# A change to a kernel

A Trainium2 kernel in raw Bass. Each change is traced through the code before it is run; then its result is given, and at the end why.

## The inputs

From the reference program:

~~~python
kernel_name = 'mk_flamingo_gated_d1_seqx_r4_9f9e9b'
~~~

The reference program's inputs, by name, type and shape:

~~~text
x: float32 [4, 1024, 256]
ctx_1024: float32 [4, 154, 256]
g_xattn: float32 [1]
g_ffn: float32 [1]
L0_xattn_Wq: float32 [256, 256]
L0_xattn_bq: float32 [256]
L0_xattn_Wk: float32 [256, 256]
L0_xattn_bk: float32 [256]
L0_xattn_Wv: float32 [256, 256]
L0_xattn_bv: float32 [256]
L0_xattn_Wo: float32 [256, 256]
L0_xattn_bo: float32 [256]
L0_ffn_W1: float32 [256, 1024]
L0_ffn_b1: float32 [1024]
L0_ffn_A1: float32 [3, 256, 8]
L0_ffn_B1: float32 [3, 8, 1024]
L0_ffn_R1: float32 [256, 3]
L0_ffn_W2: float32 [1024, 256]
L0_ffn_b2: float32 [256]
L0_ffn_A2: float32 [3, 1024, 8]
L0_ffn_B2: float32 [3, 8, 256]
L0_ffn_R2: float32 [1024, 3]
~~~

## The kernel

This version passes the check below. Parts that the changes do not touch are left out, as marked.

~~~python
from contextlib import ExitStack
import numpy as np
import concourse.bass as bass
from concourse import mybir
F32 = mybir.dt.float32
F32R = mybir.dt.float32r
ACT = mybir.ActivationFunctionType
ALU = mybir.AluOpType
AX = mybir.AxisListType
B, T, E, S, H = 4, 1024, 256, 154, 16
D = E // H
HID, NE, R = 1024, 3, 8
P = 128
CH = 512
UB = T // CH
TT = CH // P
FT = E // P
HT = HID // P
NG = H // 2
NQ = H // 4
SR = S - P
ZC = 28
NL = NE * R
W2N = E + ZC
# ... lines 25 to 27 left out
EPS = 1e-5
# ... lines 29 to 31 left out
        self.sem, self.per = sem, per
    def at(self, n, k=None):
        return self.per * n + (self.per if k is None else k)
def build(nc, x, ctx_in, wq, wkv, wo, w1, w2, a1, lora, tables, turns, out):
    with ExitStack() as stack:
        def sb(name, shape, dt=F32):
            return stack.enter_context(nc.sbuf_tensor(name, shape, dt))
        def count(name, per):
            return Count(stack.enter_context(nc.semaphore(name)), per)
# ... lines 41 to 43 left out
        xT_hi = sb("xT_hi", [P, FT, CH], F32R)
        xT_lo = sb("xT_lo", [P, FT, CH], F32R)
# ... lines 46 to 53 left out
        probs = sb("probs", [P, 8, CH])
        probs_r = sb("probs_r", [P, NQ, CH])
        q_c, q_s = probs[:, 0:2, :], probs[:, 2:4, :]
        qh = probs[:, 4:6, :].bitcast(F32R)
# ... lines 58 to 63 stand in the diff
        wo_hi, wo_lo = (sb(f"wo_{n}", [P, 2, E], F32R) for n in ("hi", "lo"))
        a1_sb = sb("a1_sb", [P, FT, 32])
        w1_hi, w1_lo = (sb(f"w1_{n}", [P, FT, HID], F32R) for n in ("hi", "lo"))
        w2_hi, w2_lo = (sb(f"w2_{n}", [P, HT, W2N], F32R) for n in ("hi", "lo"))
        lora_sb = sb("lora_sb", [LR, HID + E], F32R)
        km = sb("km", [P, NG, 2, S], F32R)
        kr = sb("kr", [P, NG * (P + 32)], F32R)
        v_sb = sb("v_sb", [P, H, 32])
        vr_sb = sb("vr_sb", [P, 4, 32])
# ... lines 73 to 79 stand in the diff
        turn = sb("turn", [P, UB, 2, CH])
        ident_r = sb("ident_r", [P, P], F32R)
        ln_s = sb("ln_s", [P, 2, TT, 6])
        ln_m = sb("ln_m", [P, 2, TT, 2])
        ln_v = sb("ln_v", [P, 2, TT])
        ln_r = sb("ln_r", [P, 2, TT])
        ln_n = sb("ln_n", [P, 2, TT])
        ln_b = sb("ln_b", [P, 2, TT])
        half = sb("half", [P, TT])
        eps = sb("eps", [P, TT])
# ... lines 90 to 109 left out
        psX = stack.enter_context(nc.psum_tensor("psX", [P, 4, CH], F32))
        psF = stack.enter_context(nc.psum_tensor("psF", [P, 3, CH], F32))
        psO = stack.enter_context(nc.psum_tensor("psO", [P, CH], F32))
        def pv_bank(g):
            return psF[:, g // 2, :] if g % 2 else psO[:, :]
# ... lines 115 to 121 stand in the diff
            if d is LAST:
                return (psX[:, 0, :], psX[:, 1, :], psF[:, 0, :], psF[:, 1, :],
                        psF[:, 2, :], psX[:, 2, :], psX[:, 3, :], psX[:, 0, :])[m]
            return psF[:, (m + 1) % 3, :]
# ... lines 126 to 139 left out
        w_lo = {n: count(f"{n}_lo", 1) for n in w_loaded}
# ... lines 141 to 144 left out
        ln1_stat, ln1_agg = count("ln1_stat", TT), count("ln1_agg", TT)
        ln1_eps, ln1_rstd, ln1_out = count("ln1_eps", 1), count("ln1_rstd", 2), count("ln1_out", TT)
        ln2_stat, ln2_agg = count("ln2_stat", TT), count("ln2_agg", TT)
        ln2_eps, ln2_rstd = count("ln2_eps", 1), count("ln2_rstd", 2)
        ln2_out_a, ln2_out_v = count("ln2_out_a", TT // 2), count("ln2_out_v", TT // 2)
        xb_ready = count("xb_ready", 1)
        xT_ps, xT_lo_s = count("xT_ps", FT), count("xT_lo_s", FT)
        xT_hi_a, xT_hi_v = count("xT_hi_a", 1), count("xT_hi_v", 1)
        x2T_ps, x2T_hi_s, x2T_lo_s = count("x2T_ps", FT), count("x2T_hi_s", FT), count("x2T_lo_s", FT)
        q_ps, q_prod, q_rot = count("q_ps", 2), count("q_prod", 4), count("q_rot", 2)
# ... lines 155 to 160 stand in the diff
        max_ps, max_red = count("max_ps", TT * NG // 2), count("max_red", TT * NG // 2)
        maxT_ps = count("maxT_ps", 2)
# ... lines 163 to 168 left out
        z1_ps, g1_v, g1_e = count("z1_ps", 1), count("g1_v", 9), count("g1_e", 1)
# ... lines 170 to 172 left out
        g2_c, g2_v, g2_e = count("g2_c", TT), count("g2_v", 16), count("g2_e", 2)
# ... lines 174 to 180 left out
        v_ps, v_evac = count("v_ps", 1), count("v_evac", 5)
        x_d = x.rearrange("b (u p k) e -> b u p k e", u=UB, k=TT)
        out_d = out.rearrange("b (u p k) e -> b u p k e", u=UB, k=TT)
        q6, q7 = probs[:, 6, :], probs[:, 7, :]
# ... lines 185 to 191 stand in the diff
        halves = {n: [t[:, :, :].rearrange("p a b -> p (a b)") for t in pair] for n, pair in
                  {"w1": (w1_hi, w1_lo), "wo": (wo_hi, wo_lo), "w2": (w2_hi, w2_lo),
                   "wq": (wq_hi, wq_lo)}.items()}
        halves["w2a"], halves["w2b"] = ([t[:, 0:n_w2] for t in halves["w2"]], [t[:, n_w2:] for t in halves["w2"]])
        halves["lora1"], halves["lora2"] = ([t, t[64:LR, :]] for t in (lora_sb[:, 0:HID], lora_sb[:, HID:HID + E]))
        def low_args(n):
            hi, lo = halves[n]
            if n in ("lora1", "lora2"):
                return dict(out=lo, in0=staged[n][64:LR, :], in1=hi[64:LR, :].bitcast(F32), op=ALU.subtract)
# ... lines 201 to 206 stand in the diff
            return psX[:, 2 + f, 0:CH // 2] if h else psF[:, 1 + f, 0:CH // 2]
        def max_unit(c, i):
# ... lines 209 to 223 left out
        def _(sp):
            sp.dma_start(x_ln[:, :, :], x_d[0, 0]).then_inc(x_loaded.sem, 16)
            def stage(n, src):
                sp.dma_start(staged[n], src).then_inc(w_loaded[n].sem, 16)
            sp.dma_start(wkv_sb[:, :, :], wkv.rearrange("(f p) n -> p f n", p=P)).then_inc(wkv_loaded.sem, 16)
            stage("wq", wq)
            sp.dma_start(tab[:, :], tables).then_inc(tab_loaded.sem, 16)
            sp.dma_start(turn[:, 0], turns[0]).then_inc(turn_loaded.sem, 16)
            stage("w1", w1)
            stage("wo", wo)
            sp.dma_start(a1_sb[:, :, :], a1.rearrange("p (f z) -> p f z", f=FT)).then_inc(a1_loaded.sem, 16)
            stage("lora1", lora[:, 0:HID])
            stage("lora2", lora[:, HID:HID + E])
            def first_rows(h, hi, lo, rows):
                for s in range(2):
                    sp.wait_ge(hi.sem, s + 1)
                    sp.dma_start(q_dst(0, s, part(h)), probs[:, 4 + s, part(h)]).then_inc(rows.sem, 16)
                for s in range(2):
                    sp.wait_ge(lo.sem, s + 1)
                    sp.dma_start(q_dst(1, s, part(h)), probs[:, s, part(h)]).then_inc(rows.sem, 16)
# ... lines 244 to 254 stand in the diff
                else:
                    sp.wait_ge(km_init.sem, 2)
                for t, s, hh in key_parts((0, 2))[0:8 if b else 6]:
                    done = k_low_s if t == 2 else k_high_s
                    sp.wait_ge(done.sem, done.at(b))
                    sp.dma_start(km_dst(t, s, hh), key_src(t, s, hh)).then_inc(k_rows.sem, 16)
            def rows_of_rest_keys(b):
                if b == 0:
                    sp.wait_ge(kr_init.sem, 2)
                for t, s, hh in key_parts(range(3)):
                    sp.dma_start(kr_dst(t, s, hh), key_src(t, s, hh)[:, P:S]).then_inc(kr_rows.sem, 16)
            def rows_of_maxima(c):
                for f in range(2):
                    sp.wait_ge(maxT_s[f].sem, maxT_s[f].at(c))
# ... lines 269 to 271 left out
            sp.wait_ge(q_zero.sem, 1)
# ... lines 273 to 287 left out
        def _(pool):
# ... lines 289 to 296 left out
            nc.gpsimd.memset(zs[:, :, NL:NL + 1].bitcast(F32), 1.0)
            nc.gpsimd.memset(zs[:, :, 64 + NL:65 + NL].bitcast(F32), 1.0).then_inc(const_p.sem, 1)
# ... lines 299 to 309 stand in the diff
                pool.wait_ge(out_s.sem, out_s.at(c, 1))
                nc.gpsimd.tensor_tensor(ln_b[:, which, :], ln_n[:, which, :], ln_r[:, which, :],
                                        ALU.mult).then_inc(out_s.sem, 1)
# ... lines 313 to 317 left out
            def stage_low(n):
                pool.wait_ge(w_hi[n].sem, 1)
                nc.gpsimd.tensor_tensor(**low_args(n)).then_inc(w_lo[n].sem, 1)
# ... lines 321 to 339 stand in the diff
            step(0, 1)
            for b in range(1, B - 1):
                step(b, 0)
# ... lines 343 to 349 stand in the diff
                return nc.scalar.activation(out_ap, in_ap, ACT.Copy, **kw)
            def stage_high(n):
                act.wait_ge(w_loaded[n].sem, 16)
                copy(halves[n][0], staged[n]).then_inc(w_hi[n].sem, 1)
            def heads_high(c, f2):
                act.wait_ge(o_back.sem, o_back.at(c, f2 + 1))
                copy(oT_hi[:, f2, :], o_t[:, f2, 1, :]).then_inc(o_hi.sem, 1)
# ... lines 357 to 359 left out
            def load(b, u, c):
                act.wait_ge(ln1_out.sem, ln1_out.at(c - 1))
                act.dma_start(x_ln[:, :, :], x_d[b, u]).then_inc(x_loaded.sem, 16)
            def reload(b, u, c, full):
                if full:
                    act.wait_ge(stored.sem, stored.at(c - 2))
                else:
                    for n in ("wo", "w2b") if u else ("lora1",):
                        act.wait_ge(w_lo[n].sem, 1)
# ... lines 369 to 390 left out
            def key_constants():
                act.wait_ge(const_p.sem, 2)
                one = [ident_0[:, HR * hh + KM:HR * hh + KM + 1].unsqueeze(2) for hh in range(2)]
                for hh in range(2):
                    copy(km[:, :, hh, :], one[hh].to_broadcast([P, NG, S])).then_inc(km_init.sem, 1)
                act.wait_ge(kr_zero.sem, 1)
                for hh in range(2):
                    rows = slice(HR * hh, HR * hh + HR)
                    copy(rest_blocks(rows), one[hh][rows].to_broadcast([HR, NG, SR])).then_inc(kr_init.sem, 1)
            def key_high(b):
                act.wait_ge(k_rot.sem, k_rot.at(b))
                copy(k_hi[:, :, :], k_c[:, :, :]).then_inc(k_high_s.sem, 1)
# ... lines 403 to 411 left out
                    for t, s, hh in key_parts((2,))[2:4]:
                        act.dma_start(km_dst(t, s, hh), key_src(t, s, hh)).then_inc(k_rows.sem, 16)
# ... lines 414 to 419 stand in the diff
                    copy(qh[:, s, part(h)], q_c[:, s, part(h)]).then_inc(done.sem, 1)
                act.wait_ge(q_zero.sem, 1)
                for s in range(2):
                    act.wait_ge(done.sem, s + 1)
# ... lines 424 to 435 stand in the diff
            def maxima_copy(c):
                act.wait_ge(maxT_ps.sem, maxT_ps.at(c, 1))
                copy(max_f[:, 0, :], psO[0:H // 2, :], scale=-1.0).then_inc(maxT_s[0].sem, 1)
            def gate2_exp(e, pr):
                act.wait_ge(g2_v.sem, g2_v.at(e, 8 * pr + 2))
                nc.scalar.activation(zex[:, 2 * pr:2 * pr + 2], zsh[:, 2 * pr:2 * pr + 2],
                                     ACT.Exp).then_inc(g2_e.sem, 1)
            def gate2_copy(e, pr):
                act.wait_ge(z2T_ps.sem, z2T_ps.at(e, pr + 1))
                copy(zT[:, 256 * pr:256 * pr + 256], psO[0:LR, 0:256]).then_inc(z2T_s.sem, 1)
# ... lines 446 to 448 left out
            def gate1_copy(d):
                act.wait_ge(z1T_ps.sem, z1T_ps.at(d))
                copy(zT[:, :], psO[0:LR, :]).then_inc(z1T_s.sem, 1)
            def step(b, u, first=False, second=False, last=False):
# ... lines 453 to 490 left out
                else:
                    for n in ("w1", "wo", "lora1", "lora2"):
                        stage_high(n)
# ... lines 494 to 499 stand in the diff
                for i, (kind, n) in enumerate(SCORE_STEPS):
                    act.wait_ge(sc_ps.sem, sc_ps.at(c, i + 1))
                    if kind == "rest":
                        dst = probs_r[:, n:n + 2, :]
                    else:
                        dst = probs[:, n % 8:n % 8 + 2, :]
                        if n >= 8:
                            act.wait_ge(pv_ps.sem, pv_ps.at(c, n // 4 - 1))
# ... lines 508 to 514 stand in the diff
                    if i == 5:
                        reload(b, u, c, full)
                    if i == 8 and u == 1 and not last:
# ... lines 518 to 525 left out
            act.dma_start(ctx_0[0:SR, 1, :], ctx_in[0, P:S]).then_inc(ctx_loaded.sem, 16)
# ... lines 527 to 558 left out
            for pr in range(2):
                act.wait_ge(y_out.sem, y_out.at(d, 2 * pr + 2))
                act.dma_start(out_d[B - 1, 1][:, 2 * pr:2 * pr + 2], x1[:, 1, 2 * pr:2 * pr + 2]).then_inc(stored.sem, 16)
            act.wait_ge(stored.sem, stored.at(d) + 16)
        @block.vector
        def _(dve):
            V = nc.vector
            def tile_stats(which, src, stat, tiles):
                for k in tiles:
                    V.bn_stats(ln_s[:, which, k, :], src[:, k, :]).then_inc(stat.sem, 1)
            def maxima_copy(c):
                dve.wait_ge(maxT_ps.sem, maxT_ps.at(c))
                V.tensor_scalar(max_f[:, 1, :], psO[0:H // 2, :], -1.0, None, ALU.mult).then_inc(maxT_s[1].sem, 1)
            def aggregate(which, c, stat, agg):
                dve.wait_ge(stat.sem, stat.at(c))
# ... lines 574 to 579 stand in the diff
                aggregate(0, c, ln1_stat, ln1_agg)
            def normalise2(d, u):
                dve.wait_ge(ln2_rstd.sem, ln2_rstd.at(d, 1))
                if d is not LAST:
                    dve.wait_ge(xT_ps.sem, xT_ps.at(d + 1))
                for k in (2, 3):
                    V.tensor_scalar(xn[:, k, :], x1[:, u, k, :], ln_m[:, 1, k, 0:1], ln_r[:, 1, k:k + 1],
                                    ALU.subtract, ALU.mult).then_inc(ln2_out_v.sem, 1)
            def gates_shift(v, n, i, K):
                nk = K.stop - K.start
                V.tensor_reduce(zmax[:, K], zc[:, K, NL:NL + NE], AX.X, ALU.max).then_inc(v.sem, 1)
                dve.wait_ge(v.sem, v.at(n, i + 1))
                V.tensor_tensor(zsh[:, K], zc[:, K, NL:NL + NE],
                                zmax[:, K].unsqueeze(2).to_broadcast([P, nk, NE]), ALU.subtract).then_inc(v.sem, 1)
            def gates_weigh(v, e, n, i, K, e_done):
                nk = K.stop - K.start
                dve.wait_ge(e.sem, e_done)
                V.reduce_sum(zsum[:, K], zex[:, K], AX.X).then_inc(v.sem, 1)
                dve.wait_ge(v.sem, v.at(n, i + 3))
                V.reciprocal(zrec[:, K], zsum[:, K]).then_inc(v.sem, 1)
                dve.wait_ge(v.sem, v.at(n, i + 4))
                V.scalar_tensor_tensor(out=zw[:, K], in0=zex[:, K], scalar=1.0 / R,
                                       in1=zrec[:, K].unsqueeze(2).to_broadcast([P, nk, NE]),
                                       op0=ALU.mult, op1=ALU.mult).then_inc(v.sem, 1)
                dve.wait_ge(v.sem, v.at(n, i + 5))
                V.tensor_tensor(zg[:, K].rearrange("p k (e r) -> p (k e) r", r=R),
                                zc[:, K, 0:NL].rearrange("p k (e r) -> p k e r", r=R),
                                zw[:, K].unsqueeze(3).to_broadcast([P, nk, NE, R]),
                                ALU.mult).then_inc(v.sem, 1)
                dve.wait_ge(v.sem, v.at(n, i + 6))
                V.tensor_copy(zs[:, K].rearrange("p k (t r) -> p k t r", r=32)[:, :, 0::2, 0:NL],
                              zg[:, K].unsqueeze(2).to_broadcast([P, nk, 2, NL])).then_inc(v.sem, 1)
                dve.wait_ge(v.sem, v.at(n, i + 7))
                V.tensor_tensor(zs[:, K, 32:32 + NL], zg[:, K], zs[:, K, 0:NL].bitcast(F32),
                                ALU.subtract).then_inc(v.sem, 1)
# ... lines 615 to 630 left out
            def first_xT_split(h, ps, hi_a, hi_v, lo):
                dve.wait_ge(ps.sem, 2)
                V.tensor_copy(xT_hi[:, 1, part(h)], first_xT(h, 1)).then_inc(hi_v.sem, 1)
                for f, hi_s in ((1, hi_v), (0, hi_a)):
                    dve.wait_ge(hi_s.sem, 1)
                    V.tensor_tensor(xT_lo[:, f, part(h)], first_xT(h, f), xT_hi[:, f, part(h)].bitcast(F32),
                                    ALU.subtract).then_inc(lo.sem, 1)
            def first_products(h, s, ps, prod):
                dve.wait_ge(turn_loaded.sem, turn_loaded.at(0))
                dve.wait_ge(ps.sem, s + 1)
                for dst, w in ((q_c, s), (q_s, 1 - s)):
                    V.scalar_tensor_tensor(out=dst[:, w, part(h)], in0=psX[:, 2 * h + s, 0:CH // 2],
                                           scalar=bq_c[:, s:s + 1], in1=turn[:, 0, w ^ s, part(h)],
                                           op0=ALU.add, op1=ALU.mult).then_inc(prod.sem, 1)
            def first_turn(h, prod, rot):
                dve.wait_ge(prod.sem, 4)
                for s, op in enumerate((ALU.subtract, ALU.add)):
                    V.tensor_tensor(q_c[:, s, part(h)], q_c[:, s, part(h)], q_s[:, s, part(h)], op).then_inc(rot.sem, 1)
            def first_low(h, hi, lo):
                for s in range(2):
                    dve.wait_ge(hi.sem, s + 1)
                    V.tensor_tensor(ql[:, s, part(h)], q_c[:, s, part(h)], qh[:, s, part(h)].bitcast(F32),
                                    ALU.subtract).then_inc(lo.sem, 1)
            def x2T_low(d, bank=2):
                for f in range(FT):
                    dve.wait_ge(x2T_hi_s.sem, x2T_hi_s.at(d, f + 1))
                    V.tensor_tensor(xT_lo[:, f, :], psX[:, bank + f, :], xT_hi[:, f, :].bitcast(F32),
# ... lines 658 to 685 stand in the diff
                if b == 0:
                    dve.wait_ge(tab_loaded.sem, 16)
                dve.wait_ge(k_ps.sem, k_ps.at(b))
                for s in range(2):
                    for dst, w in ((k_c, s), (k_s, 1 - s)):
                        V.scalar_tensor_tensor(out=dst[:, w, :], in0=key_bank(b)[:, s, :], scalar=bk_c[:, s:s + 1],
                                               in1=turn_k[:, w ^ s, :], op0=ALU.add, op1=ALU.mult).then_inc(k_prod.sem, 1)
# ... lines 693 to 696 left out
            def key_low(b):
                dve.wait_ge(k_high_s.sem, k_high_s.at(b))
                V.tensor_tensor(k_lo[:, :, :], k_c[:, :, :], k_hi[:, :, :].bitcast(F32), ALU.subtract).then_inc(k_low_s.sem, 1)
            def h_low(d, m):
                dve.wait_ge(w1_hi_s.sem, w1_hi_s.at(d, m + 1))
                V.scalar_tensor_tensor(out=h_lo[:, m, :], in0=hidden_bank(d, m), scalar=0.0,
                                       in1=h_hi[:, m, :].bitcast(F32), op0=ALU.max,
                                       op1=ALU.subtract).then_inc(w1_lo_s.sem, 1)
            def reduce_max(c, i):
                half, k, j = max_unit(c, i)
                dve.wait_ge(max_ps.sem, max_ps.at(c, i + 1))
                V.tensor_reduce(max_t[:, k, half, :].rearrange("p (h g) -> p g h", h=2)[:, 2 * j:2 * j + 2, :],
# ... lines 709 to 715 stand in the diff
            def gates2(d, pr):
                dve.wait_ge(g2_c.sem, g2_c.at(d, 3 if d is LAST - 1 and pr == 0 else 2 * pr + 2))
                K = slice(2 * pr, 2 * pr + 2)
                gates_shift(g2_v, d, 8 * pr, K)
                gates_weigh(g2_v, g2_e, d, 8 * pr, K, g2_e.at(d, pr + 1))
            def finish(d, u, k):
                dve.wait_ge(y_ps.sem, y_ps.at(d, k + 1))
                V.scalar_tensor_tensor(out=x1[:, u, k, :], in0=out_bank(d, k)[:, 0:E], scalar=gate[:, 1:2],
                                       in1=x1[:, u, k, :], op0=ALU.mult, op1=ALU.add).then_inc(y_out.sem, 1)
# ... lines 725 to 755 left out
            def step(b, u, first=False, second=False, last=False):
# ... lines 757 to 768 left out
                else:
                    if not second:
                        q_turn(c)
                    head_blocks(d, 2)
                    head_blocks(d, 3)
                    head_norm(d, 1)
# ... lines 775 to 782 stand in the diff
                        q_low(c, (1,))
                if u == 0 and not first:
# ... lines 785 to 787 left out
                if full:
                    copy_z2(e, 0)
                    copy_z2(e, 1)
                    gates2(e, 0)
# ... lines 792 to 797 stand in the diff
                    finish(e, u, 0)
                    finish(e, u, 1)
                if full:
                    copy_z2(e, 2)
# ... lines 802 to 811 left out
                if full:
                    copy_z2(e, 3)
                    gates2(e, 1)
                if first:
# ... lines 816 to 822 stand in the diff
                    gates1_shift(d)
# ... lines 824 to 831 left out
                    for m in range(HT):
                        if m < HT - 1:
                            reduce_max(c, 2 * m + 3)
                        if m == HT - 2:
                            h_low(d, m - 1)
                            maxima_copy(c)
                        if m != HT - 3:
# ... lines 839 to 845 stand in the diff
                if u == 1 and not last:
# ... lines 847 to 855 left out
                if not last and not first:
                    q_products(c + 1, 1 - u)
# ... lines 858 to 863 stand in the diff
                ins = V.memset(vr_sb[32 * j:32 * j + SR, :, DSEL:DSEL + 1], 1.0)
            ins.then_inc(const_v.sem, 1)
            dve.wait_ge(w_hi["wq"].sem, 1)
            V.tensor_tensor(**low_args("wq")).then_inc(w_lo["wq"].sem, 1)
# ... lines 868 to 883 left out
            head_back(d, 1)
# ... lines 885 to 890 stand in the diff
            gates2(e, 0)
            copy_z2(e, 3)
# ... lines 893 to 901 left out
            for m in range(HT):
                h_low(d, m)
# ... lines 904 to 914 stand in the diff
        def _(pe):
            mm = nc.tensor.matmul
# ... lines 917 to 919 left out
            def transpose_x(c, banks, src_s, ps, steady=False):
                pe.wait_ge(src_s.sem, src_s.at(c))
                for f in range(FT):
                    if steady:
                        pe.wait_ge(w1_lo_s.sem, w1_lo_s.at(c - 2, HT - 1 + f))
                    for k in range(TT):
                        ins = nc.tensor.transpose(banks[:, f, tokens(k)], xn[:, k, P * f:P * f + P], ident)
                    ins.then_inc(ps.sem, 1)
# ... lines 928 to 951 left out
                pe.wait_ge(w_lo["wq"].sem, 1)
# ... lines 953 to 964 left out
            def project_q(c):
                pe.wait_ge(xT_hi_a.sem, xT_hi_a.at(c))
                pe.wait_ge(xT_hi_v.sem, xT_hi_v.at(c))
                pe.wait_ge(xT_lo_s.sem, xT_lo_s.at(c))
                for s in range(2):
                    n = 0
                    for a, w in ((xT_hi, wq_hi), (xT_lo, wq_hi), (xT_hi, wq_lo)):
                        for f in range(FT):
# ... lines 973 to 978 stand in the diff
                if second:
                    pe.wait_ge(w_lo["wo"].sem, 1)
# ... lines 981 to 991 left out
            def project_k(b):
                pe.wait_ge(ctxT_s.sem, ctxT_s.at(b))
                for s in range(2):
                    for f in range(FT):
                        ins = mm(key_bank(b)[:, s, :], wkv_sb[:, f, P * s:P * s + P], ctxT[:, f, :],
                                 start=f == 0, stop=f == FT - 1)
                ins.then_inc(k_ps.sem, 1)
            def project_v(b):
# ... lines 1000 to 1010 stand in the diff
                for f in range(FT):
                    pe.wait_ge(done.sem, done.at(d, f + 1))
                    for k in range(TT):
                        z = router_bank(d)[32 * k:32 * k + 32, 0:P]
                        ins = mm(z, a1_sb[:, f, :], a[:, f, tokens(k)].bitcast(F32),
                                 start=first_term and f == 0, stop=not first_term and f == 1)
                return ins
            def router1(d, second=False):
                if second:
                    pe.wait_ge(a1_loaded.sem, 16)
                    for n in ("w1", "w2a", "w2b", "lora1", "lora2"):
                        pe.wait_ge(w_lo[n].sem, 1)
                    pe.wait_ge(pv_t.sem, pv_t.at(d))
                router_part(d, xT_hi, x2T_hi_s, True)
                if d is not LAST:
                    hidden_main(d, 0, second, 0, 2)
                router_part(d, xT_lo, x2T_lo_s, False).then_inc(z1_ps.sem, 1)
# ... lines 1028 to 1033 left out
            def hidden_main(d, m, second=False, first=0, end=6):
# ... lines 1035 to 1046 left out
                ops = [(a, w, f) for a, w in ((xT_hi, w1_hi), (xT_lo, w1_hi), (xT_hi, w1_lo)) for f in range(FT)]
# ... lines 1048 to 1071 left out
            def out_tile(d, k, m0=0, m1=HT):
                if k == 0 and d is not LAST:
                    pe.wait_ge(w1_hi_s.sem, w1_hi_s.at(d))
                    pe.wait_ge(w1_lo_s.sem, w1_lo_s.at(d))
                if k == 3 and m0 == 0 and d is not LAST and d is not LAST - 1:
                    pe.wait_ge(y_out.sem, y_out.at(d, 1))
                cs = slice(0, E if k == 3 and d is LAST else W2N)
                for m in range(m0, m1):
                    if k == 0 and d is LAST:
                        pe.wait_ge(w1_hi_s.sem, w1_hi_s.at(d, m + 1))
                        pe.wait_ge(w1_lo_s.sem, w1_lo_s.at(d, max(m + 1, 2)))
                    for i, (a, w) in enumerate(((h_hi, w2_hi), (h_lo, w2_hi), (h_hi, w2_lo))):
                        ins = mm(out_bank(d, k)[:, cs], a[:, m, tokens(k)], w[:, m, cs],
                                 start=m == 0 and i == 0, stop=m == HT - 1 and i == 2)
                if m1 == HT and not (k == 3 and d is LAST):
                    ins.then_inc(w2_ps.sem, 1)
# ... lines 1088 to 1093 left out
            def lora2_operand(d, pr):
                pe.wait_ge(g2_v.sem, g2_v.at(d, 8 * pr + 8))
                if pr == 1:
                    pe.wait_ge(z2T_s.sem, z2T_s.at(d, 1))
                for j in range(2):
                    ins = nc.tensor.transpose(psO[0:LR, tokens(j)].bitcast(F32R), zs[:, 2 * pr + j, :], ident_r[:, :])
                ins.then_inc(z2T_ps.sem, 1)
# ... lines 1101 to 1140 left out
            def values_rest(c, pair, first, last):
                pe.wait_ge(sc_exp.sem, sc_exp.at(c, 5))
                if pair == 1:
                    pe.wait_ge(pv_t.sem, pv_t.at(c, 1))
                    if not last:
                        pe.wait_ge(xT_lo_s.sem, xT_lo_s.at(c + 1))
# ... lines 1147 to 1151 left out
            def values(c, part, first=False):
                pe.wait_ge(sc_exp.sem, sc_exp.at(c, (3, 6, 8, 10)[part]))
                if part == 0:
# ... lines 1155 to 1160 stand in the diff
                        r = p % 4
                        j = place(r, 2 * (p // 4) + hh)
                        ins = mm(pv_bank(r)[32 * j:32 * j + 32, :], v_sb[:, 4 * r + j, :], probs[:, 2 * (n % 4) + hh, :],
                                 start=part == 0, stop=part > 0)
                ins.then_inc(pv_ps.sem, 1)
            def step(b, u, first=False, second=False, last=False):
# ... lines 1167 to 1181 left out
                if u == 0 and not first:
                    pe.wait_ge(v_evac.sem, v_evac.at(b))
                if full:
# ... lines 1185 to 1187 left out
                    out_tile(e, 2, HT // 2, HT)
                    out_tile(e, 3, 0, HT - 2)
# ... lines 1190 to 1195 stand in the diff
                    if second:
                        pe.wait_ge(q_prod.sem, q_prod.at(c))
# ... lines 1198 to 1212 left out
                    for m in range(2, HT):
# ... lines 1214 to 1222 left out
                        else:
                            hidden_main(d, m, second, 3, 5)
                            max_scores(c, 15)
# ... lines 1226 to 1231 stand in the diff
                scores(c, 2)
                if last:
# ... lines 1234 to 1243 stand in the diff
                scores(c, 4)
                if u == 1 and not last:
                    pe.wait_ge(xT_lo_s.sem, xT_lo_s.at(c + 1, 1))
# ... lines 1247 to 1258 left out
                if last:
                    out_tile(LAST - 1, 2, 5, 8)
                values(c, 2)
                if not last and not first:
# ... lines 1263 to 1270 stand in the diff
            project_k(0)
            first_transposes(0, fx_ps)
            first_transposes(1, xT_ps)
# ... lines 1274 to 1286 left out
            out_tile(e, 1, 3, HT)
            out_tile(e, 3)
            lora2_operand(e, 0)
# ... lines 1290 to 1298 stand in the diff
            hidden_main(d, 3)
            for m in range(4, HT):
                hidden_lora(d, m - 4)
                hidden_main(d, m)
            for m in range(4, HT):
# ... lines 1304 to 1316 stand in the diff
MAIN_PAIRS = (0, 1, 4, 5, 2, 3, 6, 7)
LAST = B * UB - 1
# ... lines 1319 to 1339 left out
def kernel(**inputs):
# ... lines 1341 to 1349 left out
    wq = i["L0_xattn_Wq"].T[:, perm_q].reshape(FT, P, E).transpose(1, 0, 2).reshape(P, -1)
    wkv = _np.concatenate([i["L0_xattn_Wk"].T[:, perm_q], i["L0_xattn_Wv"].T[:, perm_v]], 1)
    wo = i["L0_xattn_Wo"].T[perm_v].reshape(2, 2, 4, D, E).transpose(2, 1, 3, 0, 4).reshape(P, -1)
    w1 = i["L0_ffn_W1"].reshape(FT, P, HID).transpose(1, 0, 2).reshape(P, -1)
# ... lines 1354 to 1381 left out
~~~

## The check

Each version is built for the chip and then run in the instruction-level simulator with its race detector on. The run must end, and the outputs must be finite and agree with the reference within bounds. A version can fail by a data race, a semaphore race, a deadlock, NaN or inf, wrong values, a read of memory that it has not written, or a refusal by the build. The simulator fills memory that was never written with NaN and refuses most reads of bytes that still belong to an earlier tile.

## Change 1, to the kernel above

~~~diff
--- before.py
+++ after.py
@@ -58,6 +58,7 @@
         ql = q_c.bitcast(F32R)
         zT = sb("zT", [LR, CH], F32R)
         h_hi = sb("h_hi", [P, HT, CH], F32R)
+        x_raw = probs_r[:, 0:2, :]
         h_lo = sb("h_lo", [P, HT, CH], F32R)
         wq_hi, wq_lo = (sb(f"wq_{n}", [P, FT, E], F32R) for n in ("hi", "lo"))
         wkv_sb = sb("wkv_sb", [P, FT, 2 * E])
@@ -73,7 +74,7 @@
         k_c, k_s = sb("k_c", [P, 2, S]), sb("k_s", [P, 2, S])
         k_hi, k_lo = sb("k_hi", [P, 2, S], F32R), sb("k_lo", [P, 2, S], F32R)
         zero = sb("zero", [2 * NG, CH], F32R)
-        w2_raw = sb("w2_raw", [P, (HT - 1) * W2N])
+        w2_raw = sb("w2_raw", [P, 4 * CH])
         ctx_sb = sb("ctx_sb", [P, 2, E])
         ctxT = sb("ctxT", [P, FT, S])
         tab = sb("tab", [P, tables.shape[1]])
@@ -115,7 +116,9 @@
         def key_bank(b):
             return (psF[:, 2, 0:2 * S] if b else psO[:, 0:2 * S]).rearrange("p (a s) -> p a s", a=2)
         def q_bank(c, s):
-            return psX[:, s + 2 if c else s, :]
+            return psF[:, s + 1, :] if c == 1 else psX[:, s + 2, :]
+        def v_bank(b):
+            return psF[:, 2 if b else 0, :]
         def router_bank(d):
             return psX[:, 3 if d is LAST else 1, :]
         def hidden_bank(d, m):
@@ -155,6 +158,7 @@
         q_zero = count("q_zero", 1)
         q_hi, q_lo, q_rows = count("q_hi", 2), count("q_lo", 2), count("q_rows", 112)
         fx_ps, fx_hi_a, fx_hi_v, fx_lo = (count(f"fx_{n}", per) for n, per in (("ps", FT), ("hi_a", 1), ("hi_v", 1), ("lo", FT)))
+        x_raw_s = count("x_raw_s", FT)
         fq_ps, fq_prod, fq_rot = count("fq_ps", 2), count("fq_prod", 4), count("fq_rot", 2)
         fq_hi, fq_lo, fq_rows = count("fq_hi", 2), count("fq_lo", 2), count("fq_rows", 96)
         turn_loaded = count("turn_loaded", 16)
@@ -185,7 +189,7 @@
         flat_h = heads_t[:, :, :, :].rearrange("p a b c -> p (a b c)")
         x1_0, x1_1 = (x1[:, u, :, :].rearrange("p k e -> p (k e)") for u in range(UB))
         n_w2 = (HT - 1) * W2N
-        staged = {"wq": q6, "wo": x1_1[:, 0:2 * E], "w1": flat_h, "w2a": w2_raw[:, :],
+        staged = {"wq": q6, "wo": x1_1[:, 0:2 * E], "w1": flat_h, "w2a": w2_raw[:, 0:n_w2],
                   "w2b": x1_1[:, 2 * E:2 * E + W2N], "lora1": x1_0[0:LR, :], "lora2": q7[0:LR, 256:256 + E]}
         ident_0 = q7[:, 128:256]
         ctx_0 = probs_r[:, 3, :].rearrange("p (a e) -> p a e", a=2)
@@ -201,6 +205,10 @@
             return dict(out=lo, in0=staged[n], in1=hi.bitcast(F32), op=ALU.subtract)
         def q_dst(t, s, cs=slice(0, CH)):
             return qT[2 * t + s::8, :, cs].bitcast(F32)
+        w2_rows = w2_raw[:, :].rearrange("p (a t) -> p a t", t=CH)
+        second_q = (w2_rows[:, 0:2, :], w2_rows[:, 2:4, :], h_hi[:, 0:2, :])
+        def query(c):
+            return second_q if c == 1 else (q_c, q_s, qh)
         def part(h):
             return slice(CH // 2 * h, CH // 2 * h + CH // 2)
         def first_xT(h, f):
@@ -244,11 +252,11 @@
             def rows_of_queries(c):
                 for s in range(2):
                     sp.wait_ge(q_hi.sem, q_hi.at(c, s + 1))
-                    sp.dma_start(q_dst(0, s), probs[:, 4 + s, :]).then_inc(q_rows.sem, 16)
+                    sp.dma_start(q_dst(0, s), query(c)[2][:, s, :].bitcast(F32)).then_inc(q_rows.sem, 16)
                 sp.dma_start(qT[KM::HR, :, :].bitcast(F32), zero[:, :].bitcast(F32)).then_inc(q_rows.sem, 16)
                 for s in range(2):
                     sp.wait_ge(q_lo.sem, q_lo.at(c, s + 1))
-                    sp.dma_start(q_dst(1, s), probs[:, s, :]).then_inc(q_rows.sem, 16)
+                    sp.dma_start(q_dst(1, s), query(c)[0][:, s, :]).then_inc(q_rows.sem, 16)
             def rows_of_keys(b):
                 if b:
                     sp.wait_ge(sc_ps.sem, sc_ps.at(2 * b - 1))
@@ -299,11 +307,12 @@
             nc.gpsimd.memset(kr[:, :].bitcast(F32), 0.0).then_inc(kr_zero.sem, 1)
             nc.gpsimd.memset(v_sb[:, :, :], 0.0)
             nc.gpsimd.memset(vr_sb[:, :, :], 0.0).then_inc(v_zero.sem, 1)
-            def rstd(which, agg, eps_s, out_s, c):
-                pool.wait_ge(agg.sem, agg.at(c))
-                nc.gpsimd.tensor_tensor(ln_v[:, which, :], ln_m[:, which, :, 1], eps[:, :], ALU.add)
-                nc.gpsimd.tensor_scalar(ln_n[:, which, :], ln_m[:, which, :, 0], -1.0, None,
-                                        ALU.mult).then_inc(eps_s.sem, 1)
+            def rstd(which, agg, eps_s, out_s, c, ready=False):
+                if not ready:
+                    pool.wait_ge(agg.sem, agg.at(c))
+                    nc.gpsimd.tensor_tensor(ln_v[:, which, :], ln_m[:, which, :, 1], eps[:, :], ALU.add)
+                    nc.gpsimd.tensor_scalar(ln_n[:, which, :], ln_m[:, which, :, 0], -1.0, None,
+                                            ALU.mult).then_inc(eps_s.sem, 1)
                 pool.wait_ge(eps_s.sem, eps_s.at(c))
                 nc.gpsimd.tensor_tensor(ln_r[:, which, :], ln_v[:, which, :], half[:, :],
                                         ALU.pow).then_inc(out_s.sem, 1)
@@ -321,19 +330,25 @@
             def step(b, u, first=False, last=False):
                 c = 2 * b + u
                 if not first:
-                    rstd(1, ln2_agg, ln2_eps, ln2_rstd, c - 1)
+                    rstd(1, ln2_agg, ln2_eps, ln2_rstd, c - 1, c == 1)
                 if not last:
                     rstd(0, ln1_agg, ln1_eps, ln1_rstd, c + 1)
                 if first:
                     pool.wait_ge(q_lo.sem, q_lo.at(0))
-                    for n in ("w1", "wo", "lora1", "lora2"):
+                    stage_low("w1")
+                    for f in range(FT):
+                        pool.wait_ge(x_raw_s.sem, f + 1)
+                        nc.gpsimd.tensor_tensor(xT_lo[:, f, :], x_raw[:, f, :], xT_hi[:, f, :].bitcast(F32),
+                                                ALU.subtract).then_inc(xT_lo_s.sem, 1)
+                    pool.wait_ge(xT_lo_s.sem, xT_lo_s.at(1))
+                    for n in ("lora1", "wo", "lora2"):
                         stage_low(n)
                         pool.wait_ge(w_lo[n].sem, 1)
                     stage_low("w2a")
                     stage_low("w2b")
                     pool.wait_ge(gbo_ready.sem, 1)
                 residual_base(b, u)
-            rstd(0, ln1_agg, ln1_eps, ln1_rstd, 0)
+            rstd(0, ln1_agg, ln1_eps, ln1_rstd, 0, True)
             nc.gpsimd.memset(zero[:, :].bitcast(F32), 0.0)
             nc.gpsimd.memset(qT[:, :, :].bitcast(F32), 0.0).then_inc(q_zero.sem, 1)
             step(0, 0, first=True)
@@ -343,7 +358,7 @@
                 step(b, 1)
             step(B - 1, 0)
             step(B - 1, 1, last=True)
-            rstd(1, ln2_agg, ln2_eps, ln2_rstd, 2 * B - 1)
+            rstd(1, ln2_agg, ln2_eps, ln2_rstd, 2 * B - 1, True)
         @block.scalar
         def _(act):
             def copy(out_ap, in_ap, **kw):
@@ -414,6 +429,12 @@
             def first_xT_high(h, ps, done):
                 act.wait_ge(ps.sem, 1)
                 copy(xT_hi[:, 0, part(h)], first_xT(h, 0)).then_inc(done.sem, 1)
+            def second_xT():
+                act.wait_ge(xT_ps.sem, xT_ps.at(1))
+                copy(xT_hi[:, 0, :], psF[:, 1, :]).then_inc(xT_hi_a.sem, 1)
+                copy(xT_hi[:, 1, :], psF[:, 2, :]).then_inc(xT_hi_v.sem, 1)
+                for f in range(FT):
+                    copy(x_raw[:, f, :], psF[:, 1 + f, :]).then_inc(x_raw_s.sem, 1)
             def first_q_high(h, rot, done, rows):
                 for s in range(2):
                     act.wait_ge(rot.sem, s + 1)
@@ -424,12 +445,13 @@
                     act.dma_start(q_dst(2, s, part(h)), probs[:, 4 + s, part(h)]).then_inc(rows.sem, 16)
             def q_high(c):
                 act.wait_ge(pv_ps.sem, pv_ps.at(c - 1))
+                src, _, dst = query(c)
                 for s in range(2):
                     act.wait_ge(q_rot.sem, q_rot.at(c, s + 1))
-                    copy(qh[:, s, :], q_c[:, s, :]).then_inc(q_hi.sem, 1)
+                    copy(dst[:, s, :], src[:, s, :]).then_inc(q_hi.sem, 1)
                 for s in range(2):
                     act.wait_ge(q_hi.sem, q_hi.at(c, s + 1))
-                    act.dma_start(q_dst(2, s), probs[:, 4 + s, :]).then_inc(q_rows.sem, 16)
+                    act.dma_start(q_dst(2, s), dst[:, s, :].bitcast(F32)).then_inc(q_rows.sem, 16)
             def relu(d, m):
                 act.wait_ge(w1_ps.sem, w1_ps.at(d, m + 1))
                 nc.scalar.activation(h_hi[:, m, :], hidden_bank(d, m), ACT.Relu).then_inc(w1_hi_s.sem, 1)
@@ -494,6 +516,7 @@
                     normalise(0, x_ln, c + 1, ln1_rstd, ln1_out, (xT_ps, c))
                     act.wait_ge(tab_loaded.sem, 16)
                     nc.scalar.activation(gate[:, :], g_b, ACT.Tanh).then_inc(gate_ready.sem, 1)
+                    second_xT()
                     for n in ("w2a", "w2b"):
                         stage_high(n)
                     maxima_copy(c)
@@ -508,7 +531,7 @@
                         elif first and n == 6:
                             act.wait_ge(w_lo["lora2"].sem, 1)
                     nc.scalar.activation(dst, psX[:, 2 * (1 - i % 2):2 * (1 - i % 2) + 2, :], ACT.Exp).then_inc(sc_exp.sem, 1)
-                    if i == 2 and not last:
+                    if i == 2 and not last and not first:
                         xT_high(c + 1)
                         if u == 1:
                             ctx_copy(b + 1)
@@ -574,6 +597,10 @@
                 V.memset(pace[:, :], 0.0)
                 for k in range(TT):
                     V.bn_aggr(ln_m[:, which, k, :], ln_s[:, which, k, :]).then_inc(agg.sem, 1)
+            def variance(which, agg, eps_s, c):
+                dve.wait_ge(agg.sem, agg.at(c))
+                V.tensor_scalar(ln_v[:, which, :], ln_m[:, which, :, 1], EPS, None, ALU.add)
+                V.tensor_scalar(ln_n[:, which, :], ln_m[:, which, :, 0], -1.0, None, ALU.mult).then_inc(eps_s.sem, 1)
             def ln1_stats(c):
                 dve.wait_ge(x_loaded.sem, x_loaded.at(c))
                 tile_stats(0, x_ln, ln1_stat, range(TT))
@@ -658,28 +685,32 @@
                                     ALU.subtract).then_inc(x2T_lo_s.sem, 1)
             def q_products(c, u):
                 dve.wait_ge(turn_loaded.sem, turn_loaded.at(u))
+                cos, sin, _ = query(c)
                 for s in range(2):
                     dve.wait_ge(q_ps.sem, q_ps.at(c, s + 1))
-                    for dst, w in ((q_c, s), (q_s, 1 - s)):
+                    for dst, w in ((cos, s), (sin, 1 - s)):
                         V.scalar_tensor_tensor(out=dst[:, w, :], in0=q_bank(c, s), scalar=bq_c[:, s:s + 1],
                                                in1=turn[:, u, w ^ s, :], op0=ALU.add, op1=ALU.mult).then_inc(q_prod.sem, 1)
             def q_turn(c):
                 dve.wait_ge(q_prod.sem, q_prod.at(c))
+                cos, sin, _ = query(c)
                 for s, op in enumerate((ALU.subtract, ALU.add)):
-                    V.tensor_tensor(q_c[:, s, :], q_c[:, s, :], q_s[:, s, :], op).then_inc(q_rot.sem, 1)
+                    V.tensor_tensor(cos[:, s, :], cos[:, s, :], sin[:, s, :], op).then_inc(q_rot.sem, 1)
             def q_low(c, parts=range(2)):
+                src, _, high = query(c)
                 for s in parts:
                     dve.wait_ge(q_hi.sem, q_hi.at(c, s + 1))
-                    V.tensor_tensor(ql[:, s, :], q_c[:, s, :], qh[:, s, :].bitcast(F32), ALU.subtract).then_inc(q_lo.sem, 1)
+                    V.tensor_tensor(src[:, s, :].bitcast(F32R), src[:, s, :], high[:, s, :].bitcast(F32),
+                                    ALU.subtract).then_inc(q_lo.sem, 1)
             def values_bias(b):
                 dve.wait_ge(v_ps.sem, v_ps.at(b))
-                V.tensor_tensor(v_sb[:, :, 0:D], psF[:, 2, 0:E].rearrange("p (h d) -> p h d", d=D),
+                V.tensor_tensor(v_sb[:, :, 0:D], v_bank(b)[:, 0:E].rearrange("p (h d) -> p h d", d=D),
                                 bv_b.rearrange("p (h d) -> p h d", d=D), ALU.add).then_inc(v_evac.sem, 1)
                 for j in range(4):
                     q = slice(32 * j, 32 * j + SR)
                     own = slice(4 * D * j, 4 * D * j + 4 * D)
                     V.tensor_tensor(vr_sb[q, :, 0:D],
-                                    psF[q, 2, E:E + 4 * D].rearrange("p (j d) -> p j d", d=D),
+                                    v_bank(b)[q, E:E + 4 * D].rearrange("p (j d) -> p j d", d=D),
                                     bv_b[q, own].rearrange("p (j d) -> p j d", d=D),
                                     ALU.add).then_inc(v_evac.sem, 1)
             def key_products(b):
@@ -709,7 +740,7 @@
                                 psX[:, 2 * j:2 * j + 2, 0:2 * S].rearrange("p g (h s) -> p g h s", h=2),
                                 AX.X, ALU.max).then_inc(max_red.sem, 1)
             def copy_z2(d, k):
-                n = (2, 3, 1, 4)[k] if d is LAST - 1 else (1, 2, 4, 3)[k] if d is LAST else k + 1
+                n = (2, 3, 1, 4)[k] if d is LAST - 1 else k + 1
                 dve.wait_ge(w2_ps.sem, w2_ps.at(d, n))
                 z = psX[:, 2, 0:ZC] if d is LAST and k == 3 else out_bank(d, k)[:, E:W2N]
                 V.tensor_copy(zc[:, k, 0:ZC], z).then_inc(g2_c.sem, 1)
@@ -775,8 +806,6 @@
                     head_back(d, 1)
                     if second:
                         head_low(d, 1)
-                        q_products(c, u)
-                        q_turn(c)
                     else:
                         q_low(c, (0,))
                         head_low(d, 1)
@@ -792,6 +821,8 @@
                 if not first:
                     residual(d, 1 - u)
                     ln2_stats(d, 1 - u)
+                if second:
+                    variance(1, ln2_agg, ln2_eps, d)
                 if second:
                     q_low(c)
                 if full:
@@ -816,7 +847,10 @@
                     for i in range(16):
                         reduce_max(c, i)
                     maxima_copy(c)
+                    dve.wait_ge(w_lo["w2a"].sem, 1)
+                    q_products(1, 1)
                     values_bias(b)
+                    q_turn(1)
                     dve.wait_ge(gate_ready.sem, 1)
                     V.tensor_scalar(bo_b, bo_b, gate[:, 0:1], None, ALU.mult).then_inc(gbo_ready.sem, 1)
                 else:
@@ -839,7 +873,7 @@
                             h_low(d, m)
                         if m < HT - 2:
                             reduce_max(c, 2 * m + 4)
-                if not last:
+                if not last and not first:
                     xT_split(c + 1)
                 if first:
                     dve.wait_ge(w_lo["w1"].sem, 1)
@@ -858,6 +892,7 @@
             dve.wait_ge(const_p.sem, 5)
             V.tensor_copy(ident_r[:, :], ident_0).then_inc(const_v.sem, 1)
             ln1_stats(0)
+            variance(0, ln1_agg, ln1_eps, 0)
             dve.wait_ge(v_zero.sem, 1)
             V.memset(v_sb[:, :, DSEL:DSEL + 1], 1.0)
             for j in range(4):
@@ -885,6 +920,7 @@
             head_low(d, 1)
             residual(d, 1)
             ln2_stats(d, 1)
+            variance(1, ln2_agg, ln2_eps, d)
             copy_z2(e, 2)
             copy_z2(e, 0)
             copy_z2(e, 1)
@@ -904,11 +940,14 @@
             copy_z2(d, 0)
             copy_z2(d, 1)
             gates2(d, 0)
+            copy_z2(d, 2)
             copy_z2(d, 3)
+            K = slice(2, 4)
+            dve.wait_ge(g2_c.sem, g2_c.at(d))
+            gates_shift(g2_v, d, 8, K)
             finish(d, 1, 0)
+            gates_weigh(g2_v, g2_e, d, 8, K, g2_e.at(d))
             finish(d, 1, 1)
-            copy_z2(d, 2)
-            gates2(d, 1)
             finish(d, 1, 2)
             finish(d, 1, 3)
         @block.tensor
@@ -973,6 +1012,18 @@
                             ins = mm(q_bank(c, s), w[:, f, P * s:P * s + P], a[:, f, :], start=n == 0, stop=n == 5)
                             n += 1
                     ins.then_inc(q_ps.sem, 1)
+            def second_project_q(first, end):
+                if first == 0:
+                    pe.wait_ge(x_raw_s.sem, FT)
+                ops = [(s, xT_hi, w, f) for s in range(2) for w in (wq_hi, wq_lo) for f in range(FT)]
+                ops += [(s, xT_lo, wq_hi, f) for s in range(2) for f in range(FT)]
+                for n in range(first, end):
+                    s, a, w, f = ops[n]
+                    if n == 8:
+                        pe.wait_ge(xT_lo_s.sem, xT_lo_s.at(1))
+                    ins = mm(q_bank(1, s), w[:, f, P * s:P * s + P], a[:, f, :], start=n in (0, 4), stop=n in (9, 11))
+                    if n in (9, 11):
+                        ins.then_inc(q_ps.sem, 1)
             def project_out(d, c, second):
                 if c is not None and not second:
                     pe.wait_ge(q_prod.sem, q_prod.at(c))
@@ -1000,11 +1051,11 @@
                 if b:
                     pe.wait_ge(k_prod.sem, k_prod.at(b))
                 for f in range(FT):
-                    mm(psF[:, 2, 0:E], ctxT[:, f, 0:P], wkv_sb[:, f, E:2 * E], start=f == 0, stop=f == FT - 1)
+                    mm(v_bank(b)[:, 0:E], ctxT[:, f, 0:P], wkv_sb[:, f, E:2 * E], start=f == 0, stop=f == FT - 1)
                 for f in range(FT):
                     for j in range(4):
                         o = E + 4 * D * j
-                        ins = mm(psF[32 * j:32 * j + SR, 2, E:E + 4 * D], ctxT[:, f, P:S], wkv_sb[:, f, o:o + 4 * D],
+                        ins = mm(v_bank(b)[32 * j:32 * j + SR, E:E + 4 * D], ctxT[:, f, P:S], wkv_sb[:, f, o:o + 4 * D],
                                  start=f == 0, stop=f == FT - 1)
                 ins.then_inc(v_ps.sem, 1)
             def router_part(d, a, done, first_term):
@@ -1155,6 +1206,8 @@
                     pe.wait_ge(maxT_s[1].sem, maxT_s[1].at(c))
                     if first:
                         pe.wait_ge(const_v.sem, 2)
+                        pe.wait_ge(v_evac.sem, v_evac.at(0))
+                        pe.wait_ge(q_prod.sem, q_prod.at(1))
                 for n in (2 * part, 2 * part + 1):
                     p = MAIN_PAIRS[n]
                     for hh in range(2):
@@ -1190,6 +1243,10 @@
                 if first:
                     for i in range(16):
                         max_scores(c, i)
+                        if i == 4:
+                            transpose_x(1, psF[:, 1:3, :], ln1_out, xT_ps)
+                        if i >= 8:
+                            second_project_q(i - 8, i - 7)
                         if i == 13:
                             max_transposed(c, 0, first)
                 else:
@@ -1226,6 +1283,8 @@
                             hidden_main(d, m, second, 5)
                         hidden_lora(d, m - 1)
                     hidden_lora(d, 7)
+                if first:
+                    second_project_q(8, 12)
                 scores(c, 0)
                 max_transposed(c, 1, first)
                 scores(c, 1)
@@ -1234,10 +1293,8 @@
                     pe.wait_ge(w1_hi_s.sem, w1_hi_s.at(d))
                     pe.wait_ge(w1_lo_s.sem, w1_lo_s.at(d))
                     out_tile(LAST - 1, 2, 0, 3)
-                else:
-                    if first:
-                        pe.wait_ge(v_evac.sem, v_evac.at(b))
-                    transpose_x(c + 1, psF[:, 1:3, :], ln1_out, xT_ps, not first)
+                elif not first:
+                    transpose_x(c + 1, psF[:, 1:3, :], ln1_out, xT_ps, True)
                 if u == 1 and not last:
                     ctx_transposed(b + 1, ctx_sb)
                 scores(c, 3)
@@ -1263,8 +1320,6 @@
                     pe.wait_ge(sc_exp.sem, sc_exp.at(c, 9))
                     project_q(c + 1)
                 values(c, 3)
-                if first:
-                    project_q(c + 1)
             pe.wait_ge(const_v.sem, 1)
             ctx_transposed(0, ctx_0)
             pe.wait_ge(wkv_loaded.sem, 16)
@@ -1290,9 +1345,10 @@
             pe.wait_ge(x1_s.sem, x1_s.at(d))
             transpose_x2(d, 0)
             out_lora(e, 0)
+            router_part(d, xT_hi, x2T_hi_s, True)
             lora2_operand(e, 1)
-            router1(d)
             out_lora(e, 1)
+            router_part(d, xT_lo, x2T_lo_s, False).then_inc(z1_ps.sem, 1)
             for m in range(3):
                 hidden_main(d, m)
             lora1_operand(d)
@@ -1304,13 +1360,14 @@
                 hidden_lora(d, m)
             out_tile(d, 0)
             out_tile(d, 1)
+            out_tile(d, 2, 0, HT - 2)
+            lora2_operand(d, 0)
+            out_tile(d, 2, HT - 2, HT)
             last_routes()
-            lora2_operand(d, 0)
-            out_tile(d, 2, 0, HT // 2)
             out_lora(d, 0)
-            out_tile(d, 2, HT // 2, HT)
-            out_tile(d, 3)
+            out_tile(d, 3, 0, HT - 2)
             lora2_operand(d, 1)
+            out_tile(d, 3, HT - 2, HT)
             out_lora(d, 1)
 SCORE_STEPS = [("main", 0), ("rest", 0), ("main", 2), ("main", 4), ("rest", 2), ("main", 6),
                ("main", 8), ("main", 10), ("main", 12), ("main", 14)]
~~~

### Trace

**Step 1. Hunks in order.**
- `x_raw = probs_r[:, 0:2, :]`. `w2_raw` grows to 4*512 = 2048 columns.
- `q_bank(1, s)` moves to psF[s+1]; `v_bank(0)` is psF[0].
- New `x_raw_s` (FT = 2). `staged["w2a"]` is sliced. `query(1)` = w2_raw rows 0:2, rows 2:4, and h_hi[:, 0:2].
- SP `rows_of_queries` reads `query(c)`.
- Pool: `rstd` gets `ready`; Pool writes chunk 1's xT_lo; low-half order becomes w1, xT_lo, lora1, wo, lora2, w2a, w2b.
- ACT: `second_xT`, `q_high` through `query`, no `xT_high` in the first step.
- DVE: `variance`, q functions through `query`, `values_bias` through `v_bank`, `copy_z2` counts, chunk 1 products moved to the first step, new tail order.
- PE: `second_project_q`, `transpose_x(1)` at i == 4, new waits in `values`, new tail order.

**Step 2. Transposes of chunk 1.** PE at i == 4 waits `ln1_out.at(1)` = 8. Could this wait depend on something later than i == 4? ACT's `normalise(0, x_ln, c + 1, ...)` stands before ACT's `maxima_copy(c)`. The old kernel needed that copy for the maxima rows, ahead of DVE's `maxima_copy`. DVE's sixteen `reduce_max` and its `maxima_copy` are contiguous, so the statistics of chunk 1 already had to precede the reduce loop. Pool's `rstd(0, ..., c + 1)` precedes `if first`. No cycle is visible here.

Banks: psF[1:3] last held `first_xT(0, f)`, consumed before the first projection ends. V of batch 0 formerly sat in psF[2] and now sits in psF[0], so the transpose does not touch it.

**Step 3. Split of chunk 1.** ACT waits `xT_ps.at(1)` = 4, writes xT_hi[0], xT_hi[1], then x_raw[0], x_raw[1]. Is xT_hi still being read by the chunk 0 projection? The transposes are later PE instructions, and matmuls complete in program order. Pool waits `x_raw_s` >= 1, then >= 2; ACT is a strict FIFO and the high copies precede both. Pool first waited `q_lo.at(0)` = 2, which follows the chunk 0 projection, so the xT_lo overwrite is safe. Pool reads SBUF only, as the Trainium skill's PSUM page requires; that explains x_raw.

**Step 4. x_raw against the exponentials.** The exp of ("rest", 0), i = 1, writes probs_r[:, 0:2]. Can it overtake Pool's reads? It waits `sc_ps.at(0, 2)`. PE runs `second_project_q(8, 12)` before `scores(c, 0)`, and n == 8 waits `xT_lo_s.at(1)` = 4, Pool's second completion. That wait orders it. `ctx_0` is slot 3, outside x_raw.

**Step 5. Projection by hand.** ops 0..3 are s = 0 with xT_hi (hi f0, f1, lo f0, f1); 4..7 are s = 1; 8, 9 are s = 0 with xT_lo; 10, 11 are s = 1. Starts 0 and 4, stops 9 and 11: six terms per bank, one start each, separate banks psF[1] and psF[2]. i = 8 runs n = 0, i = 15 runs n = 7. n = 0 waits `x_raw_s` = 2, after all ACT reads of these banks. q_ps goes 2 to 3 to 4, as `q_ps.at(1, 1)` and `at(1, 2)` ask.

**Step 6. Products.** DVE waits `w_lo["w2a"]`, and Pool's low step itself waited for ACT's high step, so both readers of w2_raw are done. The chain ACT `second_xT`, `stage_high("w2a")`, Pool low needs nothing from DVE beyond the reduces. The load of turns[1] is in omitted lines; its issue point cannot be judged. `q_prod` reaches 8 = `at(1)`, then `q_turn(1)`.

Do values overwrite banks still in use? `pv_bank(1)` is psF[0] and `pv_bank(3)` is psF[1]. `values` part 0 now waits `v_evac.at(0)` = 5 and `q_prod.at(1)` = 8. `values_rest` needs sc_exp 5 against part 0's 3, and its `start` lines are omitted; the printed split (`start=part == 0`) is consistent with part 0 first.

**Step 7. h_hi[:, 0:2] as the high query.** ACT writes it in `q_high(1)`; readers are DVE `q_low(1)`, two SP DMAs and two ACT DMAs. `relu(0, 0)` overwrites slot 0. DVE reader: `second` runs ln2_stats, variance, q_low(1) consecutively, so `x2T_low(0)`, which needs that rstd, is later on DVE. The router and hidden terms with xT_lo wait on it, so w1_ps 1 follows q_low.

DMA readers: does anything wait on q_rows before `relu`? The max scores of chunk 1 need these rows. `max_scores(c, 15)` falls at m = 7, with `hidden_lora(d, m - 1)` after it. DVE reduces unit 3 before `h_low(d, 0)`. At two units per m, units 0 to 3 fall by m = 2, before `hidden_lora(d, 0)`. The deciding lines, the placement of unit 0 and the q_rows wait, are omitted. This access is the one least proven.

**Step 8. Other chunk 1 hazards.** SP's low rows read w2_raw, and no printed line writes it again. `q_high` keeps the `pv_ps.at(c - 1)` wait, so qT is not overwritten under chunk 0's scores. From c = 2 `query` returns the old buffers and `q_bank` the old psX banks. `q_products(2, 0)` in step 1 is unchanged.

**Step 9. Variance on DVE.** `agg` is waited on, then ln_v and ln_n are written and eps_s rises. Pool with `ready` waits eps_s. Counts: ln1_eps 1 by DVE, the rest by Pool. ln2_eps 1 by DVE for d = 0 (Pool's `c == 1` gives d = 0), 2..7 by Pool, 8 by DVE. DVE's last increment follows the use of Pool's previous rstd, so the increments are ordered. For xT_lo_s the order is DVE 2, Pool 4, then DVE; transposes and splits separate them.

**Step 10. Tail.** w2_ps order becomes tile 0, tile 1, tile 2, then `last_routes`: `n = k + 1` matches, with k = 3 served by psX[2]. Could finish(0) stall? It needs `out_lora(d, 0)`, hence g2_v 8 and ACT's copy. If ACT runs exp(1) first, that needs g2_v 10, which `gates_shift` gives beforehand. `gates_weigh` then reaches 16 before PE's `lora2_operand(d, 1)` needs it. Tile 3 holds 6 + 2 terms, one start and one stop.

For `LAST`, router_part(hi) moves ahead of `lora2_operand(e, 1)` into psX[3]. The old code already wrote that bank before `out_lora(e, 1)`. `out_bank` is omitted, so whether the g2_v 16 wait once protected psX[3] is not decidable.

**Step 11. Space and order of weights.** w2_raw grows by 60 columns, 240 bytes per partition; the total cannot be formed. `reload` waits wo and w2b by name or lora1, so swapping wo and lora1 takes nothing away.

**Step 12. Forecast.** No printed line leads to a failure. The riskiest access is `relu(0, 0)` over h_hi[:, 0] while row DMAs may still read it. The max-score rows ahead of the first `hidden_lora` most likely close it, and DVE's side is closed by `q_low` preceding `x2T_low`. Next come psX[3] in the tail and the unseen load of turns[1]. A pass is expected; if not, a data race.

Verdict before the run: it passes the check (chance of passing: 77 in 100).

### Result

The version passed the check. It also gave the right result on a Trainium2 chip.

## Why change 1 passed

A near version failed with a data race:

~~~text
RaceCondition: Serialization hazard (Pool instruction with Q7 core 4 reading SBUF partitions 64-79 then Pool instruction with Q7 core 0 reading SBUF partitions 64-79): the earlier instruction is Pool instruction #26 and engine Pool is only synchronized with Pool instructions through #23 when the current instruction issues; two Q7 cores both reading, or both writing, the same 16 SBUF partitions at the same time can corrupt data and hang the Pool engine (seen on trn2 hardware). Make the Pool engine wait for the earlier instruction's completion before it issues the current one.
Earlier instruction:
[cut]
~~~

From that version to this one:

~~~diff
--- before.py
+++ after.py
@@ -206,6 +206,6 @@
         def q_dst(t, s, cs=slice(0, CH)):
             return qT[2 * t + s::8, :, cs].bitcast(F32)
-        second = w2_raw[:, :].rearrange("p (a t) -> p a t", t=CH)
-        second_q = (second[:, 0:2, :], second[:, 2:4, :], h_hi[:, 0:2, :])
+        w2_rows = w2_raw[:, :].rearrange("p (a t) -> p a t", t=CH)
+        second_q = (w2_rows[:, 0:2, :], w2_rows[:, 2:4, :], h_hi[:, 0:2, :])
         def query(c):
             return second_q if c == 1 else (q_c, q_s, qh)
@@ -341,4 +341,5 @@
                         nc.gpsimd.tensor_tensor(xT_lo[:, f, :], x_raw[:, f, :], xT_hi[:, f, :].bitcast(F32),
                                                 ALU.subtract).then_inc(xT_lo_s.sem, 1)
+                    pool.wait_ge(xT_lo_s.sem, xT_lo_s.at(1))
                     for n in ("lora1", "wo", "lora2"):
                         stage_low(n)
~~~

The easiest place to break is Pool's first step. The two `xT_lo` subtractions read all 128 partitions from partition 0, so Q7 core 4 reads partitions 64-79. The next Pool operation is `stage_low("lora1")`, whose operands are `staged[n][64:LR, :]` and `hi[64:LR, :]`. Cores are counted from the operand's start, so core 0 reads partitions 64-79.

`pool.wait_ge(xT_lo_s.sem, xT_lo_s.at(1))` keeps them apart. `xT_lo_s` stands at 2 after chunk 0, the two subtractions raise it to 4, and 4 is what the wait asks.

The near version lacked that line, and its message names core 4, then core 0, both reading partitions 64-79. The earlier instruction, #26, is likely the second subtraction; the listing of the instructions is cut, so the message does not name it. The wait on `w_hi["lora1"]` is an ACT count and does not cover Pool's own reads.

The kernel before the change had `pool.wait_ge(w_lo[n].sem, 1)` after each of w1, wo, lora1 and lora2. The change drops it after w1, which is harmless before the subtractions: they start at partition 0 as w1 does.

The Trainium skill's GPSIMD page says consecutive Pool instructions are no barrier between cores. The rule on two cores reading the same partitions comes from the message.

The trace in hindsight. No step decided the case. Step 3 covers the Pool subtractions and step 11 the new order of low halves, yet neither mentions the start at partition 64 or Pool's wait for 4, so the pass was forecast without closing the real risk.

Step 6 is false in "needs nothing from DVE beyond the reduces": Pool also waits `q_lo.at(0)` = 2, which DVE's `first_low` raises. It does no harm here.

Steps 2, 7 and 10 rest partly on left-out lines; "At two units per m" in step 7 matches DVE's printed reduces (`2 * m + 3` and `2 * m + 4`), but for PE's `max_scores` it is a guess.

The clean check finds no race on `h_hi` or on psX[3] and no trouble with the load of `turns[1]`. On the chip the result was right, which by itself does not show which line orders each.

To carry over. When Pool operations are added or reordered, compare the start partitions of neighbours. If a full-height operation from partition 0 is followed by one starting at 64, look for a Pool wait on the first one's completion between them.
